# A change to a kernel

A Trainium2 kernel in Tile for eight cores. Each change is traced through the code before it is run; then its result is given, and at the end why.

## The reference

~~~python
import numpy as np
import jax
import jax.numpy as jnp
def _softmax(x, axis=-1):
    return jax.nn.softmax(x, axis=axis)
def _gelu(x):
    return jax.nn.gelu(x, approximate=True)
def _silu(x):
    return jax.nn.silu(x)
def _sigmoid(x):
    return jax.nn.sigmoid(x)
def _layernorm(x, axis=-1, eps=1e-05):
    m = jnp.mean(x, axis=axis, keepdims=True)
    v = jnp.var(x, axis=axis, keepdims=True)
    return (x - m) / jnp.sqrt(v + eps)
def _scatter_add(tgt, idx, src, axis=0):
    return tgt.at[idx].add(src)
def _segment_sum(src, seg, n):
    return jax.ops.segment_sum(src, seg, n)
kernel_name = 'mk_early_fusion_d1_tok_img256_r4_fdeaf4'
def setup_float32(seed: int=0):
    np.random.seed(seed)
    _w = jnp.asarray
    def _rec_inputs():
        import jax
        import jax.numpy as jnp
        _rk = jax.random.key(0)
        x = -7.10856e-05 + 0.999911 * jax.random.normal(jax.random.fold_in(_rk, 1), (8, 64, 128, 64), jnp.float32)
        txt = -0.000161634 + 0.479995 * jax.random.normal(jax.random.fold_in(_rk, 2), (8, 32, 64), jnp.float32)
        return (x, txt)
    x, txt = _rec_inputs()
    def _L0_tok_setup():
        import jax, jax.numpy as jnp
        import numpy as np
        PATCH_LEN = 16
        STRIDE = 8
        PAD = 8
        key = jax.random.key(0)
        k1, k2 = jax.random.split(key)
        x = jax.random.normal(k1, (32, 64, 128, 64), dtype=jnp.float32)
        in_feat = 64 * (PATCH_LEN // 2 + 1) * 2
        W = jax.random.normal(k2, (64, in_feat), dtype=jnp.float32) * 0.02
        return {'x': x, 'W': W}
    _L0_tok_all = _L0_tok_setup()
    _L0_tok_in = {k: v for k, v in _L0_tok_all.items() if k in ('W',)}
    del _L0_tok_all
    def _L0_attn_setup():
        import jax, jax.numpy as jnp
        import numpy as np
        DIM = 64
        NUM_HEADS = 4
        HEAD_DIM = DIM // NUM_HEADS
        SCALE = HEAD_DIM ** (-0.5)
        key = jax.random.key(0)
        k1, k2, k3, k4 = jax.random.split(key, 4)
        B, N, C = (2, 1024, DIM)
        x = jax.random.normal(k1, (B, N, C), dtype=jnp.float32)
        w_qkv = jax.random.normal(k2, (3 * C, C), dtype=jnp.float32) * C ** (-0.5)
        w_proj = jax.random.normal(k3, (C, C), dtype=jnp.float32) * C ** (-0.5)
        b_proj = jax.random.normal(k4, (C,), dtype=jnp.float32) * 0.02
        return {'x': x, 'w_qkv': w_qkv, 'w_proj': w_proj, 'b_proj': b_proj}
    _L0_attn_all = _L0_attn_setup()
    _L0_attn_in = {k: v for k, v in _L0_attn_all.items() if k in ('w_qkv', 'w_proj', 'b_proj')}
    del _L0_attn_all
    def _L0_ffn_setup():
        import jax, jax.numpy as jnp
        import numpy as np
        B, T, D, H, E = (16, 1024, 64, 128, 8)
        key = jax.random.key(0)
        ks = jax.random.split(key, 5)
        x = jax.random.normal(ks[0], (B, T, D), dtype=jnp.float32)
        gate_w = jax.random.normal(ks[1], (D, E), dtype=jnp.float32) * 0.02
        gate_b = jnp.zeros((E,), dtype=jnp.float32)
        W1 = jax.random.normal(ks[2], (E, D, H), dtype=jnp.float32) * 0.02
        b1 = jnp.zeros((E, H), dtype=jnp.float32)
        W2 = jax.random.normal(ks[3], (E, H, D), dtype=jnp.float32) * 0.02
        b2 = jnp.zeros((E, D), dtype=jnp.float32)
        return {'x': x, 'gate_w': gate_w, 'gate_b': gate_b, 'W1': W1, 'b1': b1, 'W2': W2, 'b2': b2}
    _L0_ffn_all = _L0_ffn_setup()
    _L0_ffn_in = {k: v for k, v in _L0_ffn_all.items() if k in ('gate_w', 'gate_b', 'W1', 'b1', 'W2', 'b2')}
    del _L0_ffn_all
    return {'x': x, 'txt': txt, 'L0_tok_W': _L0_tok_in['W'], 'L0_attn_w_qkv': _L0_attn_in['w_qkv'], 'L0_attn_w_proj': _L0_attn_in['w_proj'], 'L0_attn_b_proj': _L0_attn_in['b_proj'], 'L0_ffn_gate_w': _L0_ffn_in['gate_w'], 'L0_ffn_gate_b': _L0_ffn_in['gate_b'], 'L0_ffn_W1': _L0_ffn_in['W1'], 'L0_ffn_b1': _L0_ffn_in['b1'], 'L0_ffn_W2': _L0_ffn_in['W2'], 'L0_ffn_b2': _L0_ffn_in['b2']}
def reference_float32(x, txt, L0_tok_W, L0_attn_w_qkv, L0_attn_w_proj, L0_attn_b_proj, L0_ffn_gate_w, L0_ffn_gate_b, L0_ffn_W1, L0_ffn_b1, L0_ffn_W2, L0_ffn_b2):
    import jax
    import jax.numpy as jnp
    def _L0_tok_ref(x, W):
        import jax, jax.numpy as jnp
        import numpy as np
        PATCH_LEN = 16
        STRIDE = 8
        PAD = 8
        B, C, T, V = x.shape
        xp = jnp.pad(x, ((0, 0), (0, 0), (0, PAD), (0, 0)), mode='edge')
        Tp = T + PAD
        N = (Tp - PATCH_LEN) // STRIDE + 1
        idx = jnp.arange(N)[:, None] * STRIDE + jnp.arange(PATCH_LEN)[None, :]
        patches = xp[:, :, idx, :]
        patches = jnp.transpose(patches, (0, 4, 2, 3, 1))
        xf = jnp.fft.rfft(patches, axis=-2, norm='ortho')
        F = xf.shape[-2]
        x_real = xf.real.reshape(B, V, N, F * C)
        x_imag = xf.imag.reshape(B, V, N, F * C)
        x_emb = jnp.concatenate([x_real, x_imag], axis=-1)
        x_emb = x_emb @ W.T
        return x_emb.reshape(B, V * N, -1)
    def _L0_attn_ref(x, w_qkv, w_proj, b_proj):
        import jax, jax.numpy as jnp
        import numpy as np
        DIM = 64
        NUM_HEADS = 4
        HEAD_DIM = DIM // NUM_HEADS
        SCALE = HEAD_DIM ** (-0.5)
        B, N, C = x.shape
        H, D = (NUM_HEADS, HEAD_DIM)
        qkv = x @ w_qkv.T
        qkv = qkv.reshape(B, N, 3, H, D).transpose(2, 0, 3, 1, 4)
        q, k, v = (qkv[0], qkv[1], qkv[2])
        attn = jnp.einsum('bhnd,bhmd->bhnm', q, k) * SCALE
        attn = jax.nn.softmax(attn, axis=-1)
        out = jnp.einsum('bhnm,bhmd->bhnd', attn, v)
        out = out.transpose(0, 2, 1, 3).reshape(B, N, C)
        out = out @ w_proj.T + b_proj
        return out
    def _L0_ffn_ref(x, gate_w, gate_b, W1, b1, W2, b2):
        import jax, jax.numpy as jnp
        import numpy as np
        B, T, D, H, E = (16, 1024, 64, 128, 8)
        Bb, Tt, Dd = x.shape
        Ee = gate_w.shape[1]
        xf = x.reshape(-1, Dd)
        N = xf.shape[0]
        logits = xf @ gate_w + gate_b
        probs = jax.nn.softmax(logits, axis=-1)
        top2_vals, top2_idx = jax.lax.top_k(probs, 2)
        cw = jnp.zeros((N, Ee), dtype=xf.dtype).at[jnp.arange(N)[:, None], top2_idx].add(top2_vals)
        def step(acc, params):
            w1, bb1, w2, bb2, we = params
            h = jax.nn.gelu(xf @ w1 + bb1, approximate=False)
            y = h @ w2 + bb2
            return (acc + we[:, None] * y, None)
        out, _ = jax.lax.scan(step, jnp.zeros_like(xf), (W1, b1, W2, b2, cw.T))
        return out.reshape(Bb, Tt, Dd)
    h = _L0_tok_ref(x, L0_tok_W)
    h = jnp.concatenate([h, txt], axis=1)
    h = h + _L0_attn_ref(_layernorm(h, axis=-1), L0_attn_w_qkv, L0_attn_w_proj, L0_attn_b_proj)
    h = h + _L0_ffn_ref(_layernorm(h, axis=-1), L0_ffn_gate_w, L0_ffn_gate_b, L0_ffn_W1, L0_ffn_b1, L0_ffn_W2, L0_ffn_b2)
    return h
_drawn_inputs = setup_float32
def setup_float32(seed=0):
    import zlib
    import numpy as np
    out = dict(_drawn_inputs(seed))
    spreads = {'L0_ffn_gate_b': (0.0, 0.1), 'L0_ffn_b1': (0.0, 0.8), 'L0_ffn_b2': (0.0, 0.1)}
    factors = {'L0_ffn_W1': 7.059, 'L0_ffn_W2': 6.027}
    for name, (base, spread) in spreads.items():
        noise = np.random.default_rng([zlib.crc32(name.encode()), seed]).standard_normal(out[name].shape)
        drawn = base * np.exp(spread * noise) if base else spread * noise
        out[name] = jnp.asarray(drawn.astype(out[name].dtype))
    for name, factor in factors.items():
        out[name] = (out[name] * factor).astype(out[name].dtype)
    return out
def setup_inputs():
    return {k: jnp.asarray(v).astype(jnp.bfloat16) for k, v in setup_float32(0).items()}
def reference(**inputs):
    out = reference_float32(**{k: v.astype(jnp.float32) for k, v in inputs.items()})
    return jax.tree.map(lambda v: v.astype(jnp.bfloat16), out)
~~~

## The kernel

This version passes the check below. Parts that the changes do not touch are left out, as marked.

~~~python
import numpy as np
import concourse.bass as bass
import concourse.tile as tile
from concourse import mybir
F32 = mybir.dt.float32
F16 = mybir.dt.float16
BF16 = mybir.dt.bfloat16
I32 = mybir.dt.int32
ALU = mybir.AluOpType
ACTF = mybir.ActivationFunctionType
AX = mybir.AxisListType
ENG = mybir.EngineType
SAFE = (74.0 / 64.0) ** 2
SHIFT = 0.125
def input_shard_spec():
    m = ("core_a", "core_b", "hbm")
    return {"x": (m, None, None, None), "txt": (m, None, None)}
def kernel(tc, ins, outs):
    nc = tc.nc
    x, txt = ins["x"], ins["txt"]
    out = outs[0]
    p = np.arange(16)[None, :]
# ... lines 23 to 41 left out
    ):
        eps = cp.tile([128, 1], F32, name="eps")
        nc.vector.memset(eps[:], 1e-5)
        warm = cp.tile([128, 1], F32, name="warm")
        nc.scalar.activation(warm[:], eps[:], ACTF.Sqrt)
        dft = cp.tile([18, 16], F16, name="dft")
        nc.sync.dma_start(out=dft[:], in_=c_dft[:, :])
        wf = cp.tile([18, 64, 64], BF16, name="wf")
        nc.sync.dma_start(out=wf[:], in_=ins["L0_tok_W"][:, :].rearrange("d (r c) -> r d c", r=18))
        wqkv = cp.tile([64, 3, 64], BF16, name="wqkv")
        tx = cp.tile([32, 64], BF16, name="tx")
        nc.gpsimd.dma_start(out=tx[:], in_=txt[0])
        xs = cp.tile([128, 17, 4, 64], BF16, name="xs")
        xv = x[0].rearrange("c (n h j) v -> h c n (j v)", n=16, h=2, j=4)
        xsf = xs[:].rearrange("p n j v -> p n (j v)")
        cst = cp.tile([128, 324], F16, name="cst")
# ... lines 58 to 67 left out
        w1r = cp.tile([65, 1032], BF16, name="w1r")
# ... lines 69 to 72 left out
        wpn = cp.tile([64, 64], BF16, name="wpn")
        nc.sync.dma_start(out=wpn[:], in_=ins["L0_attn_w_proj"][:, :])
        wpa = cp.tile([65, 64], BF16, name="wpa")
        nc.sync.dma_start(out=wpa[64:65, :], in_=ins["L0_attn_b_proj"][:].unsqueeze(0))
        w2 = cp.tile([128, 8, 64], BF16, name="w2")
        nc.sync.dma_start(out=w2[:], in_=ins["L0_ffn_W2"][:, :, :].rearrange("e k m -> k e m"))
        b2 = cp.tile([8, 64], BF16, name="b2")
        nc.sync.dma_start(out=b2[:], in_=ins["L0_ffn_b2"][:, :])
        wqT = cp.tile([64, 4, 32], BF16, name="wqT")
        wkT = cp.tile([64, 4, 32], BF16, name="wkT")
        nc.vector.memset(wqT[:], 0.0)
        nc.vector.memset(wkT[:], 0.0)
        vbd = cp.tile([128, 4, 17], F16, name="vbd")
        nc.vector.memset(vbd[:], 0.0)
        kbd = cp.tile([128, 4, 32], BF16, name="kbd")
        nc.vector.memset(kbd[:], 0.0)
        qbd = cp.tile([128, 4, 32], BF16, name="qbd")
        nc.vector.memset(qbd[:], 0.0)
        nmx = cp.tile([128, 1056], BF16, name="nmx")
        nc.vector.memset(nmx[:], 0.0)
        kone = cp.tile([128, 1], F32, name="kone")
# ... lines 94 to 96 left out
        qm = cp.tile([128, 4, 1024], BF16, name="qm")
        nc.vector.memset(qm[:], 0.0)
        va = cp.tile([128, 8, 4, 17], F16, name="va")
# ... lines 100 to 102 left out
        wvT = cp.tile([64, 64], BF16, name="wvT")
        for h in range(2):
            nc.gpsimd.tensor_copy(xs[64 * h:64 * h + 64, 16], xs[64:128, 15, 3:4, :].to_broadcast([64, 4, 64]))
        oT = cp.tile([65, 1056], F16, name="oT")
        identb = cp.tile([128, 128], BF16, name="identb")
        x2T = cp.tile([128, 1056], F16, name="x2T")
        w1c = cp.tile([128, 8, 128], F16, name="w1c")
        gwc = cp.tile([64, 8], F16, name="gwc")
        hnT = cp.tile([64, 1056], F16, name="hnT")
        q_sb = cp.tile([128, 1024], BF16, name="q_sb")
        k_sb = cp.tile([128, 1024], BF16, name="k_sb")
        h_sb = cp.tile([128, 9, 64], F32, name="h_sb")
        h1 = cp.tile([128, 9, 64], F32, name="h1")
        obs = {
            0: cp.tile([128, 5, 64], BF16, name="ob0"),
            2: cp.tile([128, 2, 64], BF16, name="ob2"),
            3: cp.tile([128, 2, 64], BF16, name="ob3"),
        }
        wz = cp.tile([128, 512], BF16, name="wz")
        nc.gpsimd.memset(wz[:], 0.0)
        def warm_up(d, n):
            for _ in range(n):
                nc.tensor.matmul(d, lhsT=wz[:, 0:128], rhs=wz[:], start=True, stop=True)
        def keep_warm(n, tag):
            d = misc([128, 512], F32, "kw" + tag)
            warm_up(d[:], n)
        def misc(shape, dt, name):
            return pm.tile(shape, dt, tag="m", name=name)
        def wt_pool(shape, dt, name):
            return po.tile(shape, dt, tag="o", name=name)
        side = []
        def chain(*ops):
            for op in ops:
                op()
                if side:
                    side.pop(0)()
        def stats(src, n, tag, mv=None):
            P = src.shape[0]
            st = wk.tile([128, 4, 6], F32, name="st" + tag, tag="st")
            if mv is None:
                mv = wk.tile([128, 4, 2], F32, name="mv" + tag, tag="mv", bufs=4)
            chain(*[lambda i=i: nc.vector.bn_stats(st[:P, i, :], src[:, i, :]) for i in range(n)])
            chain(*[lambda i=i: nc.vector.bn_aggr(mv[:P, i, :], st[:P, i, :]) for i in range(n)])
            return mv
        def rstd_sqrt(mv, P, n, tag):
            v = wk.tile([128, 5], F32, name="v" + tag, tag="v")
            nc.scalar.activation(v[:P, :n], mv[:P, :n, 1], ACTF.Sqrt, bias=eps[:P])
            return v
        def rstd_recip(v, P, n, tag):
            y = wk.tile([128, 5], F32, name="y" + tag, tag="y", bufs=4)
            nc.vector.reciprocal(y[:P, :n], v[:P, :n])
            return y
        def rstd_act(mv, P, n, tag):
            return rstd_recip(rstd_sqrt(mv, P, n, tag), P, n, tag)
        def rstd_start(mv, P, n, tag):
            v = wk.tile([128, 5], F32, name="v" + tag, tag="v")
            y = wk.tile([128, 5], F32, name="y" + tag, tag="y", bufs=4)
            t = wk.tile([128, 5], F32, name="t" + tag, tag="t")
            ti = wk.tile([128, 5], I32, name="ti" + tag, tag="ti")
            chain(
                lambda: nc.vector.tensor_scalar(v[:P, :n], mv[:P, :n, 1], 1e-5, None, op0=ALU.add),
                lambda: nc.vector.tensor_scalar(ti[:P, :n], v[:P, :n].bitcast(I32), 1, None, op0=ALU.logical_shift_right),
                lambda: nc.vector.tensor_scalar(y[:P, :n].bitcast(I32), ti[:P, :n], -1.0, float(0x5F3759DF), op0=ALU.mult, op1=ALU.add),
            )
            return y, v, t
        def rstd_step(yvt, P, n):
            y, v, t = yvt
            chain(
                lambda: nc.vector.tensor_tensor(t[:P, :n], y[:P, :n], y[:P, :n], op=ALU.mult),
                lambda: nc.vector.scalar_tensor_tensor(t[:P, :n], t[:P, :n], -0.5, v[:P, :n], op0=ALU.mult, op1=ALU.mult),
                lambda: nc.vector.scalar_tensor_tensor(y[:P, :n], t[:P, :n], 1.5, y[:P, :n], op0=ALU.add, op1=ALU.mult),
            )
        def rstd_dve(mv, P, n, tag):
            yvt = rstd_start(mv, P, n, tag)
            rstd_step(yvt, P, n)
            rstd_step(yvt, P, n)
            return yvt[0]
        def apply(src, dst, mv, y, i0, n, pool_from=None):
            P = src.shape[0]
            for i in range(n):
                d, sr = dst[:, i], src[:, i, :]
                if len(d.shape) == 3:
                    sr = sr.unsqueeze(1).to_broadcast([P, 2, 64])
                eng = nc.gpsimd if pool_from is not None and i >= pool_from else nc.vector
                eng.tensor_scalar(d, sr, mv[:P, i0 + i, 0:1], y[:P, i0 + i:i0 + i + 1], op0=ALU.subtract, op1=ALU.mult)
        def transposes(src, n, tag, pool=None):
            P = src.shape[0]
            tp = (pool or misc)([64, 512], F16, "tp" + tag)
            for i in range(n):
                nc.tensor.transpose(tp[:, i * P:(i + 1) * P], src[:, i, :], ident[0:P, 0:P])
            return tp
        M = cp.tile([128, 2, 2, 2, 4, 16], F16, name="M")
        Mv = M[:].rearrange("p g t b j d -> p b j g d t")
        wd = cp.tile([64, 2, 64], BF16, name="wd")
        gr = wt_pool([64, 2, 64], F32, "gr")
        for g in range(2):
# ... lines 199 to 202 left out
            if g == 1:
                nc.vector.tensor_copy(identb[:], ident)
                wt = ps.tile([64, 4, 64], BF16, tag="s", name="wt")
# ... lines 206 to 224 left out
        hself = cp.tile([64, 4], F32, name="hself")
# ... lines 226 to 228 left out
        mv01 = wk.tile([128, 4, 2], F32, name="mvf01", tag="mv", bufs=4)
        hnt = wk.tile([32, 1, 64], F16, name="hnt", tag="hnt")
        def tokens(tiles, hp, t0=0):
            for t, i in enumerate(tiles, t0):
                k = 0
                for b in range(2):
                    for j in range(4):
                        for a in range(2):
                            n = 4 * a + i if i < 4 else 8 + 4 * ((i - 4) // 2) + 2 * a + i % 2
                            nc.tensor.matmul(hp[64 * a:64 * a + 64, t, :], lhsT=xs[:, n + b, j, :], rhs=Mv[:, b, j], start=(k == 0), stop=(k == 7))
                        k += 1
# ... lines 240 to 243 left out
        gk = cp.tile([64, 64], F32, name="gk")
        nc.vector.tensor_tensor(gk[:], gr[:, 1, :], hmask, op=ALU.mult)
        nc.vector.tensor_tensor(gk[:], gr[:, 0, :], gk[:], op=ALU.mult)
        rs = cp.tile([64, 1], F32, name="rs")
# ... lines 248 to 254 left out
        tpk = ps.tile([128, 2, 512], F32, tag="s", name="tpk")
# ... lines 256 to 261 left out
        fm = cp.tile([1, 1], F32, name="fm")
        nc.vector.tensor_reduce(fm[:], fs[:], axis=AX.X, op=ALU.max)
        flag = cp.tile([1, 1], I32, name="flag")
# ... lines 265 to 270 left out
        hn01 = wk.tile([128, 4, 64], F16, name="hn01", tag="hn")
# ... lines 272 to 274 left out
        def front_T(c, hn):
            tp = transposes(hn, 2, f"f{c}")
            nc.vector.tensor_copy(hnT[:, 256 * c:256 * c + 256], tp[:, 0:256])
        def front_qk(c):
            cols = slice(256 * c, 256 * c + 256)
            kp = misc([128, 256], F32, f"kp{c}")
            qp = ps.tile([128, 256], F32, tag="s", name="qp0") if c == 0 else misc([128, 256], F32, f"qp{c}")
            nc.tensor.matmul(kp[:], lhsT=wk2, rhs=hnT[:, cols], start=True, stop=True)
            nc.tensor.matmul(qp[:], lhsT=wq2, rhs=hnT[:, cols], start=True, stop=True)
            return kp, qp
        def front_k(c, kq):
            cols = slice(256 * c, 256 * c + 256)
            if c == 0:
                nc.scalar.activation(k_sb[:, cols], kq[0][:], ACTF.Identity, bias=kone[:])
            else:
                nc.vector.tensor_scalar(k_sb[:, cols], kq[0][:], kone[:], None, op0=ALU.add)
        def front_q(c, kq):
            cols = slice(256 * c, 256 * c + 256)
            if c == 0:
                nc.vector.tensor_copy(q_sb[:, cols], kq[1][:])
            else:
                nc.vector.tensor_tensor(q_sb[:, cols], kq[1][:], nmx[:, cols], op=ALU.add)
            eng = nc.vector if c < 2 else nc.gpsimd
            for h in range(4):
                r = slice(32 * h, 32 * h + 32)
                eng.tensor_copy(qm[r, h, cols], q_sb[r, cols])
        tpx = [ps.tile([64, 512], F16, tag="s", name="tpx0")[:], tpk[0:64, 0, :].bitcast(F16)]
# ... lines 302 to 317 left out
        def row_maxima():
            def sm(shape, dt, name):
                return ps.tile(shape, dt, tag="s", name=name)
            hnB = cp.tile([64, 1056], F16, name="hnB")
            qB = cp.tile([128, 1056], BF16, name="qB")
            kB = cp.tile([128, 1056], BF16, name="kB")
            hb = cp.tile([128, 4, 64], F16, name="hbB")
# ... lines 325 to 332 left out
            for lo in (0, 352, 704):
                qk = ps.tile([128, 2, 512], F32, tag="s", name=f"qkB{lo}")
# ... lines 335 to 338 left out
            nm = cp.tile([128, 4, 32], BF16, name="nmB")
            nc.vector.memset(nm[:], 0.0)
            ma = cp.tile([128, 2], F32, name="maB")
            for t in range(9):
                P = 32 if t == 8 else 128
                for h in range(4):
                    r = slice(32 * h, 32 * h + 32)
                    lq = qB[r, 128 * t:128 * t + P]
                    s = ps.tile([128, 2, 512], F32, tag="s", name=f"sB{t}_{h}")
# ... lines 348 to 366 left out
        def front_v(c):
            vp = misc([128, 2, 64], F32, f"vp{c}")
            for t in range(2):
                nc.tensor.matmul(vp[:, t, :], lhsT=hnT[:, 256 * c + 128 * t:256 * c + 128 * t + 128], rhs=wvT[:], start=True, stop=True)
            nc.vector.tensor_copy(va[:, 2 * c:2 * c + 2, :, 0:16], vp[:].rearrange("p t (h d) -> p t h d", h=4))
        kbd2 = kbd[:].rearrange("p h d -> p (h d)")
# ... lines 373 to 386 left out
        def gen_front23():
            rstd_step(yvt23, 128, 4)
            hn = wk.tile([128, 4, 64], F16, name="hn23", tag="hn")
# ... lines 390 to 411 left out
            wg = misc([128, 8], F32, "wg")
            nc.tensor.matmul(wg[:], lhsT=cen, rhs=w1r[:, 1024:1032], start=True, stop=True)
            nc.vector.tensor_copy(gwc[:], wg[0:64, :])
        T0 = {0: 0, 2: 4, 3: 6, 1: 8}
        NT = {0: 4, 2: 2, 3: 2, 1: 1}
        COL = {0: 0, 2: 512, 3: 768, 1: 1024}
        o_ps = {}
        started = set()
        def av(c, idx, lhsT, rhs):
            if c not in o_ps:
                o_ps[c] = misc([128, 1, 4, 17], F32, "o1") if c == 1 else po.tile([128, 4, 4, 17], F32, tag="o", name=f"o{c}")
            nc.tensor.matmul(o_ps[c][idx], lhsT=lhsT, rhs=rhs, start=c not in started, stop=False, skip_group_check=True)
            started.add(c)
        class Unit:
            def __init__(self, c, qt, nq, kts, hp):
                self.a = (c, qt, nq, kts, hp)
            def S(self):
                c, qt, nq, kts, hp = self.a
                w = 128 * nq
                self.s = ps.tile([128, 2, 512], F32, tag="s", name=f"s{c}_{qt}_{kts[0]}_{hp}")
                for ki, kt in enumerate(kts):
                    for j in range(2):
                        nc.tensor.matmul(self.s[:, j, w * ki:w * ki + w], lhsT=k_sb[:, 128 * kt:128 * kt + 128], rhs=qm[:, 2 * hp + j, 128 * qt:128 * qt + w], start=True, stop=True)
            def E(self):
                c, qt, nq, kts, hp = self.a
                self.p = ppool.tile([128, 2, 512], BF16, tag="pt", name=f"p{c}_{qt}_{kts[0]}_{hp}")
                nc.scalar.activation(self.p[:], self.s[:], ACTF.Exp)
            def AV(self):
                c, qt, nq, kts, hp = self.a
                w = 128 * nq
                for j in range(2):
                    h = 2 * hp + j
                    for ki, kt in enumerate(kts):
                        for t in range(nq):
                            av(c, np.s_[:, qt + t - T0[c], h, :], self.p[:, j, w * ki + 128 * t:w * ki + 128 * t + 128], va[:, kt, h, :])
        class TextKeys:
            def __init__(self, c):
                self.c = c
            def S(self):
                c = self.c
                w = 128 * NT[c]
                self.s = misc([128, 512], F32, f"sx{c}")
                nc.tensor.matmul(self.s[:, 0:w], lhsT=kbd2, rhs=q_sb[:, COL[c]:COL[c] + w], start=True, stop=True)
            def E(self):
                w = 128 * NT[self.c]
                self.p = ppool.tile([128, 512], BF16, tag="pt", name=f"px{self.c}")
                nc.scalar.activation(self.p[:, 0:w], self.s[:, 0:w], ACTF.Exp)
            def AV(self):
                for t in range(NT[self.c]):
                    av(self.c, np.s_[:, t, :, :], self.p[:, 128 * t:128 * t + 128], vbd[:])
        class TextQueries:
            def S(self):
                self.s = ps.tile([128, 8, 128], F32, tag="s", name="st")
                for kt in range(8):
                    nc.tensor.matmul(self.s[:, kt, :], lhsT=k_sb[:, 128 * kt:128 * kt + 128], rhs=qbd2, start=True, stop=True)
                self.s2 = misc([128, 128], F32, "stt")
                nc.tensor.matmul(self.s2[:], lhsT=kbd2, rhs=qbd2, start=True, stop=True)
            def E(self):
                self.p = ppool.tile([128, 8, 128], BF16, tag="pt", name="ptx")
                nc.scalar.activation(self.p[:], self.s[:], ACTF.Exp)
                self.p2 = ppool.tile([128, 128], BF16, tag="ptt", name="ptt", bufs=1)
                nc.scalar.activation(self.p2[:], self.s2[:], ACTF.Exp)
            def AV(self, heads=(0, 1)):
                for h in heads:
                    for kt in range(8):
                        av(1, np.s_[0:32, 0, h, :], self.p[:, kt, 32 * h:32 * h + 32], va[:, kt, h, :])
                    av(1, np.s_[0:32, 0, h, :], self.p2[:, 32 * h:32 * h + 32], vbd[:, h, :])
        cws, cwTs, cwBs = {}, {}, {}
        mvs = {k: cp.tile([128, n, 2], F32, name=f"mv_{k}") for k, n in ((0, 5), (2, 2), (3, 2))}
        zs = {k: cp.tile([128, n, 8], F32, name=f"z_{k}") for k, n in ((0, 5), (2, 2), (3, 2))}
        mks = {k: cp.tile([128, n, 8], F32, name=f"mk_{k}") for k, n in ((0, 5), (2, 2), (3, 2))}
        nc.gpsimd.memset(mvs[0][:], 1.0)
        nc.gpsimd.memset(zs[0][:], 0.0)
        nc.gpsimd.memset(mks[0][:], 0.0)
        WAIT = {0: (2, 1, 2, 1, 1, 2, 1, 2, 2), 2: (2, 1, 1, 1, 1, 1, 1, 1, 1), 3: (1,) * 9}
        cw_dram = {c: nc.dram_tensor(f"cw_dram{c}", [8, w], F16) for c, w in ((0, 128), (1, 32))}
        def post(k):
            parts = [(0, 4, 128, 0), (1, 1, 32, 4)] if k == 0 else [(k, 2, 128, 0)]
            N = 5 if k == 0 else 2
            W = WAIT[k]
            mv, z, mk = mvs[k], zs[k], mks[k]
            h1c, xns, gs = {}, {}, {}
            on = wk.tile([128, 5, 64], F16, name=f"on{k}", tag="on")
            for c, n, P, i0 in parts:
                rc = wk.tile([128, 16], F32, name=f"rc{c}", tag="rc")
                ov = o_ps[c][0:P, 0:n].rearrange("p t h d -> p (t h) d")
                nc.vector.reciprocal(rc[0:P, 0:4 * n], ov[:, :, 16])
                nc.vector.tensor_tensor(
                    on[0:P, i0:i0 + n].rearrange("p t (h d) -> p (t h) d", h=4), ov[:, :, 0:16],
                    rc[0:P, 0:4 * n].unsqueeze(2).to_broadcast([P, 4 * n, 16]), op=ALU.mult)
            yield W[0]
            for c, n, P, i0 in parts:
                tp = transposes(on[0:P, i0:i0 + n], n, f"o{c}")
                nc.vector.tensor_copy(oT[0:64, COL[c]:COL[c] + n * P], tp[:, 0:n * P])
            yield W[1]
            for c, n, P, i0 in parts:
                pj = misc([128, 4, 64], F32, f"pj{c}")
                for t in range(n):
                    nc.tensor.matmul(pj[0:P, t, :], lhsT=oT[:, COL[c] + P * t:COL[c] + P * t + P], rhs=wpa[:], start=True, stop=True)
                h1c[c] = h1[0:P, T0[c]:T0[c] + n, :]
                chain(lambda: nc.vector.tensor_tensor(h1c[c], pj[0:P, 0:n, :], h_sb[0:P, T0[c]:T0[c] + n, :], op=ALU.add))
                stats(h1c[c], n, f"p{c}", mv[0:P, i0:i0 + n])
            yield W[2]
            yvt = rstd_start(mv, 128, N, f"p{k}")
            rstd_step(yvt, 128, N)
            yield W[3]
            rstd_step(yvt, 128, N)
            y = yvt[0]
            yield W[4]
            for c, n, P, i0 in parts:
                xns[c] = wk.tile([128, n, 2, 64], F16, name=f"xn{c}", tag=f"xn{n}")
                apply(h1c[c], xns[c][0:P], mv, y, i0, n, {0: 3, 1: 0}.get(c))
            yield W[5]
            for c, n, P, i0 in parts:
                col = COL[c]
                tx2 = misc([128, 512], F16, f"tx{c}")
                for i in range(n):
                    nc.tensor.transpose(tx2[:, i * P:(i + 1) * P], xns[c][0:P, i].rearrange("p a d -> p (a d)"), ident[0:P, 0:P])
                nc.vector.tensor_scalar(x2T[:, col:col + n * P], tx2[:, 0:n * P], SHIFT, None, op0=ALU.add)
            yield W[6]
            for c, n, P, i0 in parts:
                g = misc([128, 4, 8], F32, f"g{c}")
                for t in range(n):
                    nc.tensor.matmul(g[0:P, t, :], lhsT=x2T[0:64, COL[c] + P * t:COL[c] + P * t + P], rhs=gwc[:], start=True, stop=True)
                m8 = wk.tile([128, 4, 8], F32, name=f"m8{c}", tag="m8")
                for t in range(n):
                    nc.vector.max(m8[0:P, t, :], g[0:P, t, :])
                nc.vector.tensor_tensor(z[0:P, i0:i0 + n], g[0:P, 0:n], m8[0:P, 0:n, 0:1].to_broadcast([P, n, 8]), op=ALU.subtract)
                nc.vector.tensor_tensor(mk[0:P, i0:i0 + n], g[0:P, 0:n], m8[0:P, 0:n, 1:2].to_broadcast([P, n, 8]), op=ALU.is_ge)
            yield W[7]
            th = wk.tile([128, 5, 8], F32, name=f"th{k}", tag="th")[:, 0:N]
            nc.scalar.activation(th, z[:], ACTF.Tanh, scale=0.5)
            dn = wk.tile([128, 5, 8], F32, name=f"dn{k}", tag="dn")[:, 0:N]
            sm = wk.tile([128, 5], F32, name=f"sm{k}", tag="sm")[:, 0:N]
            cw = cp.tile([128, N, 8], F16, name=f"cw{k}")
            ops = [
                lambda: nc.vector.tensor_scalar(dn, th, -1.0, 1.0, op0=ALU.mult, op1=ALU.add),
                lambda: nc.vector.reciprocal(dn, dn),
                lambda: nc.vector.scalar_tensor_tensor(th, th, 1.0, dn, op0=ALU.add, op1=ALU.mult),
                lambda: nc.vector.tensor_reduce(sm, th, axis=AX.X, op=ALU.add),
                lambda: nc.vector.reciprocal(sm, sm),
                lambda: nc.vector.tensor_tensor(th, th, mk[:], op=ALU.mult),
                lambda: nc.vector.tensor_tensor(cw[:], th, sm.unsqueeze(2).to_broadcast([128, N, 8]), op=ALU.mult),
            ]
            side.extend(ops)
            yield W[8]
            for c, n, P, i0 in parts:
                cws[c] = cw[:, i0:i0 + n]
                ct = misc([8, 512], F16, f"ct{c}")
                for t in range(n):
                    nc.tensor.transpose(ct[:, P * t:P * t + P], cws[c][0:P, t, :], ident[0:P, 0:P])
                cwT = cp.tile([8, 512], F16, name=f"cwT{c}")
# ... lines 564 to 567 left out
            if k == 0:
                for c, w in ((1, 32), (0, 128)):
                    cwB = cp.tile([128, 8, w], F16, name=f"cwB{c}")
                    nc.sync.dma_start(out=cwB[:], in_=cw_dram[c][:, :].unsqueeze(0).to_broadcast([128, 8, w]))
                    cwBs[c] = cwB
        class Moe:
            def __init__(self, c, t):
                self.c, self.t, self.P, self.n = c, t, (32 if c == 1 else 128), f"{c}_{t}"
                self.late = c > 1 and t == 0
            def up(self):
                P, c0 = self.P, COL[self.c] + self.P * self.t
                self.s = ps.tile([128, 2, 4, 128], F32, tag="s", name="m" + self.n)
                for e in range(8):
                    j = e % 2
                    nc.tensor.matmul(self.s[:, j, e // 2, 0:P], lhsT=w1c[64 * j:64 * j + 64, e, :], rhs=x2T[64 * j:64 * j + 64, c0:c0 + P], start=True, stop=True)
            def gelu(self):
                P = self.P
                self.hid = wk.tile([128, 2, 4, 128], BF16, name="hid" + self.n, tag="hid", bufs=5)
                nc.scalar.activation(self.hid[:, :, :, 0:P], self.s[:, :, :, 0:P], ACTF.Gelu)
            def down(self):
                P = self.P
                self.y = misc([128, 8, 64], F32, "y" + self.n)
                for e in range(8):
                    nc.tensor.matmul(self.y[0:P, e, :], lhsT=self.hid[:, e % 2, e // 2, 0:P], rhs=w2[:, e, :], start=True, stop=True)
            def scale(self):
                P = self.P
                self.ys = wk.tile([128, 8, 64], BF16, name="ys" + self.n, tag="ys", bufs=3)
                nc.vector.tensor_tensor(self.ys[0:P], self.y[0:P], cws[self.c][0:P, self.t, :].unsqueeze(2).to_broadcast([P, 8, 64]), op=ALU.mult)
            def start_acc(self):
                P = self.P
                self.a = (misc if self.late else wt_pool)([128, 64], F32, "acc" + self.n)
                nc.tensor.matmul(self.a[0:P], lhsT=cwTs[self.c][:, P * self.t:P * self.t + P], rhs=b2[:], start=True, stop=False)
            def acc(self):
                P = self.P
                self.start_acc()
                for e in range(8):
                    nc.tensor.matmul(self.a[0:P], lhsT=identb[0:P, 0:P], rhs=self.ys[0:P, e, :], start=False, stop=(e == 7))
            def pool_scale(self):
                P = self.P
                self.hs = wk.tile([128, 2, 4, 128], BF16, name="hs" + self.n, tag="hs", bufs=3)
                cw = cwBs[self.c][:].rearrange("p (m j) q -> p j m q", j=2)
                for j in range(2):
                    nc.gpsimd.tensor_tensor(self.hs[:, j, :, 0:P], self.hid[:, j, :, 0:P], cw[:, j], op=ALU.mult)
            def direct(self):
                P = self.P
                self.start_acc()
                for e in range(8):
                    nc.tensor.matmul(self.a[0:P], lhsT=self.hs[:, e % 2, e // 2, 0:P], rhs=w2[:, e, :], start=False, stop=(e == 7))
            def fin(self):
                P, c, t = self.P, self.c, self.t
                ob = obs[0][0:P, 4, :] if c == 1 else obs[c][:, t, :]
                nc.vector.tensor_tensor(ob, self.a[0:P], h1[0:P, T0[c] + t, :], op=ALU.add)
        ov0 = out[:, 0:1024, :].rearrange("r (v s a t) d -> s a v r (t d)", v=64, s=2, a=2, t=4)
        ovr = out[:, 0:1024, :].rearrange("r (v q a t) d -> q a v r (t d)", v=64, q=4, a=2, t=2)
        def ship(c):
            n = NT[c]
            F = 320 if c == 0 else 64 * n
            every = cp.tile([128, 8, F], BF16, name=f"every{c}")
            with tc.collective(replica_groups=[list(range(8))], shared_outs=[every[:]], sems=1) as cc:
                (recv,) = cc.sems
                inc = cc.remote_dma_broadcast_einops(every[:], obs[c][:].rearrange("p t d -> p (t d)"), remote_sem=recv, repeat="R p f -> S p R f")
                cc.wait_inc(recv, inc, acquire=[every[:]])
            for a in range(2):
                dst = ov0[0][a] if c == 0 else ovr[c][a]
                nc.sync.dma_start(out=dst, in_=every[64 * a:64 * a + 64, :, 0:64 * n])
            if c == 0:
                nc.sync.dma_start(out=out[:, 1024:1056, :].rearrange("r p d -> p r d"), in_=every[0:32, :, 256:320])
        units = []
        for kts in ((0, 1),):
            units += [Unit(0, 0, 2, kts, 0), Unit(0, 0, 2, kts, 1), Unit(0, 2, 2, kts, 0), Unit(0, 2, 2, kts, 1)]
        for kt in range(2, 8):
            if kt == 7:
                units += [TextKeys(0), TextQueries()]
            units += [Unit(0, 0, 4, (kt,), 0), Unit(0, 0, 4, (kt,), 1)]
        e1 = len(units)
        units += [Unit(2, 4, 2, (0, 1), 0), Unit(2, 4, 2, (0, 1), 1)]
        for k in range(2, 8, 2):
            units += [Unit(2, 4, 2, (k, k + 1), 0), Unit(2, 4, 2, (k, k + 1), 1)]
        units += [TextKeys(2)]
        e2 = len(units)
        units += [Unit(3, 6, 2, (0, 1), 0), Unit(3, 6, 2, (0, 1), 1)]
        for k in range(2, 8, 2):
            units += [Unit(3, 6, 2, (k, k + 1), 0), Unit(3, 6, 2, (k, k + 1), 1)]
        units += [TextKeys(3)]
        fill = []
        def text_rest(unit):
            unit.AV((2, 3))
            yield 1
        def advance():
            for e in list(fill):
                e[1] -= 1
                if e[1] <= 0:
                    w = next(e[0], None)
                    if w is None:
                        fill.remove(e)
                    else:
                        e[1] = w
        units[0].S()
        kq1 = front_qk(1)
        units[0].E()
        front_q(1, kq1)
        units[1].S()
        units[1].E()
        front_v(0)
        units[2].S()
        front_k(1, kq1)
        front_v(1)
        units[0].AV()
        fill.append([gen_front23(), 0])
        nu = len(units)
        for u in range(2, nu):
            if u == e1:
                units[u - 1].AV()
            if u + 1 < nu:
                units[u + 1].S()
            units[u].E()
            if u != e1:
                units[u - 1].AV()
            for k, e in ((0, e1), (2, e2)):
                if u == e:
                    fill.append([post(k), 0])
            if isinstance(units[u - 1], TextQueries):
                fill.append([text_rest(units[u - 1]), 1])
            if u + 1 < nu:
                advance()
        T = [Moe(1, 0), Moe(0, 0), Moe(0, 1), Moe(0, 2), Moe(0, 3), Moe(2, 0), Moe(2, 1), Moe(3, 0), Moe(3, 1)]
        p3 = post(3)
        p2 = fill.pop()[0]
        assert not fill
        def drain_side():
            while side:
                side.pop(0)()
        T[0].up()
        next(p2)
        units[-1].AV()
        T[1].up()
        next(p3)
        keep_warm(4, "a")
        T[0].gelu()
        T[0].pool_scale()
        T[1].gelu()
        next(p2)
        T[1].pool_scale()
        next(p3)
        T[2].up()
        next(p3)
        keep_warm(2, "b")
        next(p3)
        T[2].gelu()
        T[3].up()
        T[3].gelu()
        T[2].down()
        T[4].up()
        T[4].gelu()
        T[2].scale()
        next(p3)
        drain_side()
        T[3].down()
        T[5].up()
        T[5].gelu()
        next(p3)
        T[3].scale()
        T[2].acc()
        T[2].fin()
        T[4].down()
        T[6].up()
        T[6].gelu()
        next(p3)
        next(p2, None)
        T[0].direct()
        T[0].fin()
        T[3].acc()
        T[4].scale()
        T[3].fin()
        next(p3)
        T[7].up()
        T[5].down()
        T[8].up()
        next(p3)
        T[7].gelu()
        T[8].gelu()
        T[4].acc()
        T[4].fin()
        T[1].direct()
        T[1].fin()
        ship(0)
        T[6].down()
        T[5].scale()
        T[5].acc()
        chain(T[6].scale, T[5].fin, T[6].acc, T[6].fin)
        drain_side()
        ship(2)
        T[7].down()
        next(p3, None)
        T[7].scale()
        T[7].acc()
        T[8].down()
        T[7].fin()
        T[8].scale()
        T[8].acc()
        T[8].fin()
        ship(3)
~~~

## The check

Each version is built for the chip and then run in the instruction-level simulator with its race detector on. The run must end, and the outputs must be finite and agree with the reference within bounds. A version can fail by a data race, a semaphore race, a deadlock, NaN or inf, wrong values, a read of memory that it has not written, or a refusal by the build. The simulator fills memory that was never written with NaN and refuses most reads of bytes that still belong to an earlier tile. Tile gives a tile its slot at its first write; tiles of one tag take their slots in the order in which the code first writes them, while other ready work may be reordered; a deadlock over slots is found when the kernel is built.

## Change 1, to the kernel above

~~~diff
--- before.py
+++ after.py
@@ -445,20 +445,19 @@
                         for t in range(nq):
                             av(c, np.s_[:, qt + t - T0[c], h, :], self.p[:, j, w * ki + 128 * t:w * ki + 128 * t + 128], va[:, kt, h, :])
         class TextKeys:
-            def __init__(self, c):
-                self.c = c
+            def __init__(self, cs, qt):
+                self.cs, self.qt = cs, qt
             def S(self):
-                c = self.c
-                w = 128 * NT[c]
-                self.s = misc([128, 512], F32, f"sx{c}")
-                nc.tensor.matmul(self.s[:, 0:w], lhsT=kbd2, rhs=q_sb[:, COL[c]:COL[c] + w], start=True, stop=True)
+                self.s = misc([128, 512], F32, f"sx{self.qt}")
+                nc.tensor.matmul(self.s[:], lhsT=kbd2, rhs=q_sb[:, 128 * self.qt:128 * self.qt + 512], start=True, stop=True)
             def E(self):
-                w = 128 * NT[self.c]
-                self.p = ppool.tile([128, 512], BF16, tag="pt", name=f"px{self.c}")
-                nc.scalar.activation(self.p[:, 0:w], self.s[:, 0:w], ACTF.Exp)
-            def AV(self):
-                for t in range(NT[self.c]):
-                    av(self.c, np.s_[:, t, :, :], self.p[:, 128 * t:128 * t + 128], vbd[:])
+                self.p = ppool.tile([128, 512], BF16, tag="px", name=f"px{self.qt}", bufs=1)
+                nc.scalar.activation(self.p[:], self.s[:], ACTF.Exp)
+            def AV(self, c=None):
+                c = self.cs[0] if c is None else c
+                for t in range(NT[c]):
+                    k = T0[c] + t - self.qt
+                    av(c, np.s_[:, t, :, :], self.p[:, 128 * k:128 * k + 128], vbd[:])
         class TextQueries:
             def S(self):
                 self.s = ps.tile([128, 8, 128], F32, tag="s", name="st")
@@ -471,7 +470,7 @@
                 nc.scalar.activation(self.p[:], self.s[:], ACTF.Exp)
                 self.p2 = ppool.tile([128, 128], BF16, tag="ptt", name="ptt", bufs=1)
                 nc.scalar.activation(self.p2[:], self.s2[:], ACTF.Exp)
-            def AV(self, heads=(0, 1)):
+            def AV(self, heads=(0,)):
                 for h in heads:
                     for kt in range(8):
                         av(1, np.s_[0:32, 0, h, :], self.p[:, kt, 32 * h:32 * h + 32], va[:, kt, h, :])
@@ -483,8 +482,33 @@
         nc.gpsimd.memset(mvs[0][:], 1.0)
         nc.gpsimd.memset(zs[0][:], 0.0)
         nc.gpsimd.memset(mks[0][:], 0.0)
-        WAIT = {0: (2, 1, 2, 1, 1, 2, 1, 2, 2), 2: (2, 1, 1, 1, 1, 1, 1, 1, 1), 3: (1,) * 9}
+        WAIT = {0: (2, 1, 2, 1, 1, 2, 1, 2, 3), 2: (1, 1, 1, 1, 1, 1, 1, 1, 1), 3: (1,) * 9}
         cw_dram = {c: nc.dram_tensor(f"cw_dram{c}", [8, w], F16) for c, w in ((0, 128), (1, 32))}
+        def post_head(on, mv, h1c, parts):
+            for c, n, P, i0 in parts:
+                rc = wk.tile([128, 16], F32, name=f"rc{c}", tag="rc")
+                ov = o_ps[c][0:P, 0:n].rearrange("p t h d -> p (t h) d")
+                nc.vector.reciprocal(rc[0:P, 0:4 * n], ov[:, :, 16])
+                nc.vector.tensor_tensor(
+                    on[0:P, i0:i0 + n].rearrange("p t (h d) -> p (t h) d", h=4), ov[:, :, 0:16],
+                    rc[0:P, 0:4 * n].unsqueeze(2).to_broadcast([P, 4 * n, 16]), op=ALU.mult)
+            yield
+            for c, n, P, i0 in parts:
+                tp = transposes(on[0:P, i0:i0 + n], n, f"o{c}")
+                nc.vector.tensor_copy(oT[0:64, COL[c]:COL[c] + n * P], tp[:, 0:n * P])
+            yield
+            for c, n, P, i0 in parts:
+                pj = misc([128, 4, 64], F32, f"pj{c}")
+                for t in range(n):
+                    nc.tensor.matmul(pj[0:P, t, :], lhsT=oT[:, COL[c] + P * t:COL[c] + P * t + P], rhs=wpa[:], start=True, stop=True)
+                h1c[c] = h1[0:P, T0[c]:T0[c] + n, :]
+                chain(lambda: nc.vector.tensor_tensor(h1c[c], pj[0:P, 0:n, :], h_sb[0:P, T0[c]:T0[c] + n, :], op=ALU.add))
+                stats(h1c[c], n, f"p{c}", mv[0:P, i0:i0 + n])
+            yield
+        def post_text():
+            on = wk.tile([128, 5, 64], F16, name="ont", tag="on")
+            for _ in post_head(on, mvs[0], {}, [(1, 1, 32, 4)]):
+                yield 1
         def post(k):
             parts = [(0, 4, 128, 0), (1, 1, 32, 4)] if k == 0 else [(k, 2, 128, 0)]
             N = 5 if k == 0 else 2
@@ -492,26 +516,12 @@
             mv, z, mk = mvs[k], zs[k], mks[k]
             h1c, xns, gs = {}, {}, {}
             on = wk.tile([128, 5, 64], F16, name=f"on{k}", tag="on")
-            for c, n, P, i0 in parts:
-                rc = wk.tile([128, 16], F32, name=f"rc{c}", tag="rc")
-                ov = o_ps[c][0:P, 0:n].rearrange("p t h d -> p (t h) d")
-                nc.vector.reciprocal(rc[0:P, 0:4 * n], ov[:, :, 16])
-                nc.vector.tensor_tensor(
-                    on[0:P, i0:i0 + n].rearrange("p t (h d) -> p (t h) d", h=4), ov[:, :, 0:16],
-                    rc[0:P, 0:4 * n].unsqueeze(2).to_broadcast([P, 4 * n, 16]), op=ALU.mult)
-            yield W[0]
-            for c, n, P, i0 in parts:
-                tp = transposes(on[0:P, i0:i0 + n], n, f"o{c}")
-                nc.vector.tensor_copy(oT[0:64, COL[c]:COL[c] + n * P], tp[:, 0:n * P])
-            yield W[1]
-            for c, n, P, i0 in parts:
-                pj = misc([128, 4, 64], F32, f"pj{c}")
-                for t in range(n):
-                    nc.tensor.matmul(pj[0:P, t, :], lhsT=oT[:, COL[c] + P * t:COL[c] + P * t + P], rhs=wpa[:], start=True, stop=True)
-                h1c[c] = h1[0:P, T0[c]:T0[c] + n, :]
-                chain(lambda: nc.vector.tensor_tensor(h1c[c], pj[0:P, 0:n, :], h_sb[0:P, T0[c]:T0[c] + n, :], op=ALU.add))
-                stats(h1c[c], n, f"p{c}", mv[0:P, i0:i0 + n])
-            yield W[2]
+            head = post_head(on, mv, h1c, parts[:1])
+            for n in range(3):
+                next(head)
+                yield W[n]
+            if k == 0:
+                h1c[1] = h1[0:32, 8:9, :]
             yvt = rstd_start(mv, 128, N, f"p{k}")
             rstd_step(yvt, 128, N)
             yield W[3]
@@ -555,6 +565,8 @@
             ]
             side.extend(ops)
             yield W[8]
+            while side:
+                side.pop(0)()
             for c, n, P, i0 in parts:
                 cws[c] = cw[:, i0:i0 + n]
                 ct = misc([8, 512], F16, f"ct{c}")
@@ -570,10 +582,10 @@
                     cwB = cp.tile([128, 8, w], F16, name=f"cwB{c}")
                     nc.sync.dma_start(out=cwB[:], in_=cw_dram[c][:, :].unsqueeze(0).to_broadcast([128, 8, w]))
                     cwBs[c] = cwB
+        accs = {}
         class Moe:
             def __init__(self, c, t):
                 self.c, self.t, self.P, self.n = c, t, (32 if c == 1 else 128), f"{c}_{t}"
-                self.late = c > 1 and t == 0
             def up(self):
                 P, c0 = self.P, COL[self.c] + self.P * self.t
                 self.s = ps.tile([128, 2, 4, 128], F32, tag="s", name="m" + self.n)
@@ -594,8 +606,10 @@
                 self.ys = wk.tile([128, 8, 64], BF16, name="ys" + self.n, tag="ys", bufs=3)
                 nc.vector.tensor_tensor(self.ys[0:P], self.y[0:P], cws[self.c][0:P, self.t, :].unsqueeze(2).to_broadcast([P, 8, 64]), op=ALU.mult)
             def start_acc(self):
-                P = self.P
-                self.a = (misc if self.late else wt_pool)([128, 64], F32, "acc" + self.n)
+                P, g = self.P, self.c if self.c > 1 else 0
+                if g not in accs:
+                    accs[g] = misc([128, 2, 64], F32, f"acc{g}") if g else wt_pool([128, 5, 64], F32, "acc0")
+                self.a = accs[g][:, 4 if self.c == 1 else self.t, :]
                 nc.tensor.matmul(self.a[0:P], lhsT=cwTs[self.c][:, P * self.t:P * self.t + P], rhs=b2[:], start=True, stop=False)
             def acc(self):
                 P = self.P
@@ -613,10 +627,11 @@
                 self.start_acc()
                 for e in range(8):
                     nc.tensor.matmul(self.a[0:P], lhsT=self.hs[:, e % 2, e // 2, 0:P], rhs=w2[:, e, :], start=False, stop=(e == 7))
-            def fin(self):
-                P, c, t = self.P, self.c, self.t
-                ob = obs[0][0:P, 4, :] if c == 1 else obs[c][:, t, :]
-                nc.vector.tensor_tensor(ob, self.a[0:P], h1[0:P, T0[c] + t, :], op=ALU.add)
+        def fin(c):
+            n = NT[c]
+            nc.vector.tensor_tensor(obs[c][:, 0:n, :], accs[c][:, 0:n, :], h1[:, T0[c]:T0[c] + n, :], op=ALU.add)
+            if c == 0:
+                nc.vector.tensor_tensor(obs[0][0:32, 4, :], accs[0][0:32, 4, :], h1[0:32, 8, :], op=ALU.add)
         ov0 = out[:, 0:1024, :].rearrange("r (v s a t) d -> s a v r (t d)", v=64, s=2, a=2, t=4)
         ovr = out[:, 0:1024, :].rearrange("r (v q a t) d -> q a v r (t d)", v=64, q=4, a=2, t=2)
         def ship(c):
@@ -636,23 +651,23 @@
         for kts in ((0, 1),):
             units += [Unit(0, 0, 2, kts, 0), Unit(0, 0, 2, kts, 1), Unit(0, 2, 2, kts, 0), Unit(0, 2, 2, kts, 1)]
         for kt in range(2, 8):
-            if kt == 7:
-                units += [TextKeys(0), TextQueries()]
+            if kt == 6:
+                units += [TextKeys((0,), 0), TextQueries()]
             units += [Unit(0, 0, 4, (kt,), 0), Unit(0, 0, 4, (kt,), 1)]
         e1 = len(units)
-        units += [Unit(2, 4, 2, (0, 1), 0), Unit(2, 4, 2, (0, 1), 1)]
-        for k in range(2, 8, 2):
+        tk = TextKeys((2, 3), 4)
+        for k in range(0, 8, 2):
             units += [Unit(2, 4, 2, (k, k + 1), 0), Unit(2, 4, 2, (k, k + 1), 1)]
-        units += [TextKeys(2)]
+            if k == 2:
+                units += [tk]
         e2 = len(units)
-        units += [Unit(3, 6, 2, (0, 1), 0), Unit(3, 6, 2, (0, 1), 1)]
-        for k in range(2, 8, 2):
+        for k in range(0, 8, 2):
             units += [Unit(3, 6, 2, (k, k + 1), 0), Unit(3, 6, 2, (k, k + 1), 1)]
-        units += [TextKeys(3)]
         fill = []
         def text_rest(unit):
-            unit.AV((2, 3))
-            yield 1
+            for h in range(1, 4):
+                unit.AV((h,))
+                yield 1
         def advance():
             for e in list(fill):
                 e[1] -= 1
@@ -683,13 +698,17 @@
             units[u].E()
             if u != e1:
                 units[u - 1].AV()
+            if u == e2 + 1:
+                tk.AV(3)
             for k, e in ((0, e1), (2, e2)):
                 if u == e:
-                    fill.append([post(k), 0])
+                    if k:
+                        fill.insert(0, [post(2), 2])
+                    else:
+                        fill.extend([[post_text(), 0], [post(0), 0]])
             if isinstance(units[u - 1], TextQueries):
                 fill.append([text_rest(units[u - 1]), 1])
-            if u + 1 < nu:
-                advance()
+            advance()
         T = [Moe(1, 0), Moe(0, 0), Moe(0, 1), Moe(0, 2), Moe(0, 3), Moe(2, 0), Moe(2, 1), Moe(3, 0), Moe(3, 1)]
         p3 = post(3)
         p2 = fill.pop()[0]
@@ -698,72 +717,68 @@
             while side:
                 side.pop(0)()
         T[0].up()
+        units[-1].AV()
+        next(p3)
         next(p2)
-        units[-1].AV()
         T[1].up()
-        next(p3)
-        keep_warm(4, "a")
+        keep_warm(2, "a")
         T[0].gelu()
         T[0].pool_scale()
+        next(p3)
         T[1].gelu()
+        T[1].pool_scale()
         next(p2)
-        T[1].pool_scale()
+        keep_warm(1, "b")
         next(p3)
         T[2].up()
-        next(p3)
-        keep_warm(2, "b")
-        next(p3)
         T[2].gelu()
+        next(p3)
         T[3].up()
         T[3].gelu()
+        T[4].up()
         T[2].down()
-        T[4].up()
+        T[2].scale()
         T[4].gelu()
-        T[2].scale()
         next(p3)
         drain_side()
-        T[3].down()
         T[5].up()
         T[5].gelu()
-        next(p3)
-        T[3].scale()
+        T[3].down()
+        next(p3)
         T[2].acc()
-        T[2].fin()
-        T[4].down()
         T[6].up()
         T[6].gelu()
-        next(p3)
+        T[3].scale()
+        next(p3)
+        T[4].down()
         next(p2, None)
+        next(p3)
+        T[7].up()
+        T[7].gelu()
+        T[4].scale()
+        T[3].acc()
         T[0].direct()
-        T[0].fin()
-        T[3].acc()
-        T[4].scale()
-        T[3].fin()
-        next(p3)
-        T[7].up()
+        T[1].direct()
         T[5].down()
+        next(p3)
         T[8].up()
-        next(p3)
-        T[7].gelu()
         T[8].gelu()
         T[4].acc()
-        T[4].fin()
-        T[1].direct()
-        T[1].fin()
+        chain(T[5].scale)
+        T[6].down()
+        T[5].acc()
+        chain(T[6].scale, lambda: fin(0))
         ship(0)
-        T[6].down()
-        T[5].scale()
-        T[5].acc()
-        chain(T[6].scale, T[5].fin, T[6].acc, T[6].fin)
+        T[6].acc()
+        T[7].down()
         drain_side()
+        fin(2)
         ship(2)
-        T[7].down()
         next(p3, None)
         T[7].scale()
+        T[8].down()
         T[7].acc()
-        T[8].down()
-        T[7].fin()
         T[8].scale()
         T[8].acc()
-        T[8].fin()
+        fin(3)
         ship(3)
~~~

### Trace

**1. Hunks in order.**
- `TextKeys`: takes chunk list `cs` and `qt`. `S` covers 512 columns, the exponentials go to a new tag `px` (`bufs=1`), and `AV(c)` picks a chunk.
- `TextQueries.AV`: default heads become `(0,)`.
- `WAIT`: last entry for 0 becomes 3, first entry for 2 becomes 1.
- `post_head`/`post_text`: text attention gets its own generator, with tile `ont` in tag `on`. `post` calls `post_head` with `parts[:1]`.
- `post`: flushes `side` before its last step.
- `start_acc`/`fin`: one PSUM tile per chunk, `accs[0]` [128,5,64] in tag `o`, `accs[2]`/`accs[3]` [128,2,64] in tag `m`.
- Units: text units move from kt 7 to kt 6, and `tk` sits after k = 2.
- `text_rest`: one head per trip. Loop: `tk.AV(3)`, new fill order, unconditional `advance()`.
- Tail: reordered.

**2. Text keys, indices.** `TextKeys((0,),0)` reads `q_sb[:, 0:512]`. `AV()` gives k = 0..3, slices up to 512. `tk` has qt 4 and reads `q_sb[:, 512:1024]`. For c = 2, k = 4+t-4 = 0,1; for c = 3, k = 6+t-4 = 2,3, columns 256:512. These equal the old `COL` ranges 512 and 768. The [128,512] F32 output is 2048 bytes, exactly one bank. `px` adds 1 KiB per partition.

**3. Is `px` overwritten while chunk 3 needs it?** New indices are TK 12, TQ 13, kt6 14–15, kt7 16–17, e1 = 18. Then come nine units with `tk` at 22, e2 = 27, eight units, nu = 35. `px0` is read at u = 13. `px4` is written at 22 and read at 23 for c = 2 and at u = 28 for c = 3. No third `px` tile exists, so the slot is not reassigned in between.

**4. Do the earlier text units read finished inputs?** `units[13].S()` is emitted at u = 12 and reads all of `k_sb`. The old kt6 unit was emitted at u = 11 and read columns 768:896, part of the one 256-column write by `front_k(3)`, so that write precedes u = 12. `TextQueries` first reads `va` at u = 14, while old unit 12 read `va[:,6]` at 13, and `front_v(3)` writes kt 6 and 7 together. Who fills `kbd`, `qbd` and `vbd` lies in left-out lines of `front_text`/`gen_front23`; the printed lines only show the zeroing memsets. This stays unknown.

**5. Are all heads of `o1` done before `post_text`?** At u = 14 head 0 is emitted, and `text_rest` is appended with 1. `advance()` emits head 1 at 14, head 2 at 15 and head 3 at 16; the generator ends at 17. `post_text` starts at 18. `o1` holds one `m` slot until then. The query exponentials `ptx` stay in `pt` until u = 16, and their readers read no later `pt` tile.

**6. Fill schedule.** `post_text` runs at 18, 19, 20 and ends at 21. `post(0)`: steps at 18, 20, 21, 23, 24, 25, 27, 28, 30, then +3 = 33, where it ends. Its `rstd_start` at 23 reads `mvs[0]` index 4, written by `post_text` at 20; other rows come from the memset 1.0. `h1c[1] = h1[0:32, 8:9, :]` is the slice `post_text` wrote, since T0[1] = 8. `post(2)` is inserted at 27 with 2, starts at 28 and makes seven steps by 34. After the loop `fill` holds only `post(2)`, so the pop takes it and `assert not fill` holds, provided `gen_front23` ended as before.

**7. Does `o3` block on `o2`?** `o3` is first written at u = 28 by `units[27].AV()`, just before `post(2)` step 1 reads `o2` in code. If tag `o` has one slot, the `o3` write waits for those reads. The reads depend only on `o2` writes emitted up to u = 27 (including `tk.AV(2)` at 23) and on small SBUF tiles. None needs `o3`, and those writes come before the `o3` write in code, so this is a delay, not a cycle.

**8. Side queue.** `post(0)` extends `side` at 30. Chains of `post(2)` pop some, and the flush at 33 empties it before `cws` is transposed. `post(2)` and `post(3)` flush the same way. Every reader of `cw` therefore follows its seven operations in code.

**9. Tail counts.** `p2` has steps 8, 9, 10 left and gets `next`, `next`, `next(p2, None)`. `p3` gets nine plain `next` calls and one with a default: ten steps. Step 7 of `p3` writes `x2T` for chunk 3 before `T[7].up()`. Step 10 sets `cws[3]` before `T[7].scale()`. `cws[2]` exists before `T[5].scale`. `cwBs` exists from u = 33, before `T[0].pool_scale()`. `units[-1].AV()` precedes the first `next(p3)`, and `tk.AV(3)` came at 28, so `o3` is complete.

**10. Accumulators sharing a bank.** `accs[0]` is 1280 bytes, one bank. Groups are emitted as T2, T3, T0, T1, T4, each from `start=True` to `stop=(e == 7)`. The Trainium skill's PSUM page says a first matmul clears the bits of the whole bank, not the data. Would T3's start fall inside T2's group? `start_acc` needs only `cwTs` and `b2`, so it is ready early. However, all are TensorE writes to one bank of one tile, and two TensorE accesses there keep queue order under the bank tracking; PSUM writes land in issue order by the same page. A finished group loses only its bits. T0 writes partitions 0:32 of column group 4, and nothing adds to it later. `accs[2]` (T5, T6) and `accs[3]` (T7, T8) are sequential too.

**11. `fin`.** `fin(0)` follows T4, T0 and T1 in code and reads [128,4,64] plus [0:32,4]; T0 to T4 wrote just these. It takes one PSUM and one SBUF input on VectorE with fp32 PSUM reads, which is legal. `fin(2)` follows `T[6].acc()`; `fin(3)` follows `T[8].acc()`. VectorE against TensorE on a bank is serialized within the tile. Rows 32:128 of `obs[0]` index 4 were not written by the old `fin` either; any initial write is in unseen lines and no line of it changed.

**12. Slots in the tail.** With only two `m` slots: y5 is freed by `T[5].scale`, then y6 and `acc2`, then y7 after `T[6].scale`. `fin(2)` frees `acc2` before ct3, and `T[7].scale` frees y7 before y8, then `acc3`. No allocation waits on a later tile of its tag. `s`: T0, T1, then each `up` follows an earlier `gelu`, at most two live. `hid` (5), `hs` (3) and `ys` (3) are never exceeded without an emitted reader. `acc0` takes tag `o` after `o3` is read, and nothing else wants it.

**13. Weighing.** No printed line leads to a failure. The riskiest new access is the shared accumulator bank, closed by whole groups from `start=True` to `stop=(e == 7)` in TensorE queue order. The residue is the earlier use of `kbd`/`qbd`/`vbd`, whose writers are unseen. The forecast is a pass.

Verdict before the run: it passes the check (chance of passing: 83 in 100).

### Result

The version passed the check.

## Why change 1 passed

A near version produced NaN or inf:

~~~text
concourse.bass_interp.WorkerFailure: Worker process crashed during simulation: 1 (exit code 1), 2 (exit code 1), 3 (exit code 1), 4 (exit code 1), 5 (exit code 1), 6 (exit code 1), 7 (exit code 1), 8 (exit code 1)
Worker 1 raised bass_rust.NonfiniteError: ct0_1673 has 4096 nan elements, 100%
(The other workers' errors are in this exception's `raised`, and on stderr.)
~~~

From that version to this one:

~~~diff
--- before.py
+++ after.py
@@ -566,4 +566,6 @@
             side.extend(ops)
             yield W[8]
+            while side:
+                side.pop(0)()
             for c, n, P, i0 in parts:
                 cws[c] = cw[:, i0:i0 + n]
@@ -702,11 +704,10 @@
                 if u == e:
                     if k:
-                        fill.insert(0, [post(2), 1])
+                        fill.insert(0, [post(2), 2])
                     else:
                         fill.extend([[post_text(), 0], [post(0), 0]])
             if isinstance(units[u - 1], TextQueries):
                 fill.append([text_rest(units[u - 1]), 1])
-            if u + 1 < nu:
-                advance()
+            advance()
         T = [Moe(1, 0), Moe(0, 0), Moe(0, 1), Moe(0, 2), Moe(0, 3), Moe(2, 0), Moe(2, 1), Moe(3, 0), Moe(3, 1)]
         p3 = post(3)
~~~

The easiest place to break is `cw`. `post(0)` only queues its seven weight operations with `side.extend(ops)`, the last of which writes `cw[:]`. The step after `yield W[8]` transposes `cws[c]`. Tile orders accesses as the code emits them, so a transpose emitted before that last operation reads an unwritten tile.

`post(0)` queues at u = 30 and transposes at 33. `post(2)` stands ahead of it in `fill`. In the near version `[post(2), 1]` first runs at 27. Its `rstd_start` with one `rstd_step` falls at 30, before the queue is filled. Only the three-operation `rstd_step` at 31 pops the queue; `apply` at 32 and the transposes at 33 call no `chain`. Three of seven operations are emitted, `cw[:]` is unwritten, and `ct0` is all NaN: 8 × 512 = 4096 elements, as the message says.

Here `[post(2), 2]` starts at 28. Its chains pop six operations at 31 and the seventh at 32. `while side:` before the transposes secures the order whatever the counts. By this count either edit alone would have sufficed for `ct0` (not run). The unconditional `advance()` gives `post(2)` its seventh step at 34, which the tail needs. The rule comes from the code and the simulator's NaN fill.

On a chip. No chip run of this version is shown, and a pass in the simulator leaves that open.

The trace in hindsight. The forecast was right. Step 8 decided it, naming the flush before `cws` is transposed. One phrase there is false: "Chains of `post(2)` pop some, and the flush at 33 empties it". The chains pop six at 31 and one at 32, all seven, so at 33 the flush finds `side` empty.

The schedule in step 6 recounts correctly. The final ranking put the shared accumulator bank first, whereas the near failure lay in the `side` queue. Step 10 closed that bank on the right ground: Tile gives two TensorE accesses to one bank of one tile queue order, which keeps T3's early-ready start out of T2's group although the groups write disjoint columns.

Step 4 left the writers of `kbd`, `qbd` and `vbd` open, and step 6 assumed the end of `gen_front23`; both rest on left-out lines. The pass settles these for the check. Steps 7 and 12 assumed slot counts that are not printed; the pass shows no build deadlock.

To carry over. When deferred operations are emitted by pops in other generators, count the pops between the queueing and the first emitted read of their result after any change to waits or order, or flush the queue before that read.
